# A change to a kernel

A Trainium2 kernel in raw Bass. Each change is traced through the code before it is run; then its result is given, and at the end why.

## The inputs

From the reference program:

~~~python
kernel_name = 'mk_cond_seq_d2_seqx_r4_2cb022'
~~~

The reference program's inputs, by name, type and shape:

~~~text
x: float32 [128, 64, 256]
cond_1024: float32 [128, 256]
mask_BxS_bf1: bool [128, 64]
L0_cond_g1_w: float32 [256, 256]
L0_cond_g1_b: float32 [256]
L0_cond_b1_w: float32 [256, 256]
L0_cond_b1_b: float32 [256]
L0_cond_a1_w: float32 [256, 256]
L0_cond_a1_b: float32 [256]
L0_cond_g2_w: float32 [256, 256]
L0_cond_g2_b: float32 [256]
L0_cond_b2_w: float32 [256, 256]
L0_cond_b2_b: float32 [256]
L0_cond_a2_w: float32 [256, 256]
L0_cond_a2_b: float32 [256]
L0_cond_ln1_g: float32 [256]
L0_cond_ln1_b: float32 [256]
L0_cond_ln2_g: float32 [256]
L0_cond_ln2_b: float32 [256]
L0_cond_qkv_w: float32 [256, 768]
L0_cond_qkv_b: float32 [768]
L0_cond_proj_w: float32 [256, 256]
L0_cond_proj_b: float32 [256]
L0_cond_fc1_w: float32 [256, 1024]
L0_cond_fc1_b: float32 [1024]
L0_cond_fc2_w: float32 [1024, 256]
L0_cond_fc2_b: float32 [256]
L1_cond_wq: float32 [256, 256]
L1_cond_bq: float32 [256]
L1_cond_wk: float32 [256, 256]
L1_cond_bk: float32 [256]
L1_cond_wv: float32 [256, 256]
L1_cond_bv: float32 [256]
L1_cond_wo: float32 [256, 256]
L1_cond_bo: float32 [256]
L1_cond_ln1_g: float32 [256]
L1_cond_ln1_b: float32 [256]
L1_cond_ada1_w: float32 [256, 512]
L1_cond_ada1_b: float32 [512]
L1_cond_ln2_g: float32 [256]
L1_cond_ln2_b: float32 [256]
L1_cond_ada2_w: float32 [256, 512]
L1_cond_ada2_b: float32 [512]
L1_cond_ff_w1: float32 [256, 1024]
L1_cond_ff_b1: float32 [1024]
L1_cond_ff_w2: float32 [1024, 256]
L1_cond_ff_b2: float32 [256]
~~~

## The kernel

This version passes the check below. Parts that the changes do not touch are left out, as marked.

~~~python
from contextlib import ExitStack
import concourse.bass as bass
from concourse import mybir
F32 = mybir.dt.float32
F32R = mybir.dt.float32r
U8 = mybir.dt.uint8
ALU = mybir.AluOpType
ACT = mybir.ActivationFunctionType
AX = mybir.AxisListType
P = 128
NB, S, D = 128, 64, 256
H, HD = 16, 16
FF = 4 * D
KC = D // P
MC = FF // P
TILE = 512
G = TILE // P
TB = TILE // S
NT = NB * S // TILE
# ... lines 20 to 27 left out
W_QKV, W_PROJ = 0, KC * 3 * D
W_FF1 = W_PROJ + KC * D
W_FF2 = W_FF1 + KC * FF
W_ALL = W_FF2 + MC * D
BY_WEIGHTS = ((0, 0), (1, 0), (0, 1))
BY_TOKENS = ((0, 0), (0, 1), (1, 0))
def build(nc, t, out):
    ctx = ExitStack()
    with ctx:
# ... lines 37 to 40 left out
        def sem(name):
            return ctx.enter_context(nc.semaphore(name))
        x_tiles = t["x"].rearrange("b s d -> (b s) d").rearrange("(t g p) d -> t p g d", g=G, p=P)
        mid = nc.dram_tensor("mid", [NB * S, D], F32, kind="Internal").ap()
        mid_tiles = mid.rearrange("(t g p) d -> t p g d", g=G, p=P)
        out_tiles = out.rearrange("b s d -> (b s) d").rearrange("(t g p) d -> t p g d", g=G, p=P)
        gates = [nc.dram_tensor(f"gates{n}", [NB, D], F32, kind="Internal").ap() for n in range(2)]
        gbias = [nc.dram_tensor(f"gated_bias{n}", [NB, D], F32, kind="Internal").ap() for n in range(2)]
        gate_tiles = [g.rearrange("(t g b) d -> t b g d", g=G, b=2) for g in gates]
        gbias_tiles = [g.rearrange("(t g b) d -> t b g d", g=G, b=2) for g in gbias]
        mask_rows = nc.dram_tensor("mask_rows", [NB, S], F32, kind="Internal").ap()
        mask_tiles = mask_rows.rearrange("(t b) s -> t (b s)", b=TB)
        wgt = [sb("wgt_hi", [P, W_ALL], F32R), sb("wgt_lo", [P, W_ALL], F32R)]
        TE = G * D
        raw = sb("w_raw", [P, 2 * TE])
        def tokens(ap):
            return ap.rearrange("p (g d) -> p g d", g=G)
        x_buf = sb("x_in", [P, TE])
        x_in = tokens(x_buf[:, :])
        res_buf = sb("x_res", [P, TE])
        x_res = tokens(res_buf[:, :])
        zn_buf = sb("zn", [P, TE])
        zn = tokens(zn_buf[:, :])
        wm = sb("x1_bias", [P, 2 * TE])
        x1b, x1m = tokens(wm[:, 0:TE]), tokens(wm[:, TE:2 * TE])
        gate_buf = sb("gates", [P, 3 * TE])
        gate1, gbias1, gate2 = (tokens(gate_buf[:, n * TE:(n + 1) * TE]) for n in range(3))
        rot = sb("rotation", [P, 3 * TE])
        rot_sin, rot_swap, rot_sum = (rot[:, n * TE:(n + 1) * TE].rearrange("p (r n) -> p r n", r=KC) for n in range(3))
# ... lines 70 to 73 left out
        qpad = [sb(f"q_pad{n}", [P, KC, 2, 2, NX, S], F32R) for n in range(2)]
# ... lines 75 to 85 left out
        bo_bc = sb("bo_bc", [P, D])
        b2_bc = sb("b2_bc", [P, D])
        qk_bias = sb("qk_bias", [P, 2, 2 * KC])
        v_bias = sb("v_bias", [P, 2, NX])
        b1_col = sb("b1_col", [P, 2, MC])
# ... lines 91 to 101 left out
        nb2 = sb("nb2", [P, G])
        minus_half = sb("minus_half", [P, G])
        rtab = sb("rtab", [P, 2, S])
        mrow = sb("mrow", [P, TILE], F32R)
        mean_w = sb("mean_w", [P, P], F32R)
# ... lines 107 to 113 stand in the diff
        mask01 = exps[:, 0, 0:2 * S].rearrange("p (a s) -> p a s", a=2)
        mask_add = exps[:, 0, 2 * S:3 * S]
        bias_rows = exps[:, 1, :].rearrange("p (n d) -> p n d", n=2)
        cond_sb = hact[:, 0, 0:D]
        gate_row = hact[0:1, 1, :].rearrange("p (n d) -> p n d", n=2)
        gate_rows = hact[:, 1, :].rearrange("p (n d) -> p n d", n=2)
        gbias_rows = hact[:, 0, :].rearrange("p (n d) -> p n d", n=2)
        A = [bank("A0"), bank("A1")]
        B = [bank("B0"), bank("B1")]
        C = bank("C")
# ... lines 124 to 130 stand in the diff
        mask_out, w_lo_v, bias_rows_in = sem("mask_out"), sem("w_lo_values"), sem("bias_rows_in")
        sem_ident, pad_zero, consts_ready, v_blank = sem("ident_ready"), sem("pad_zero"), sem("consts_ready"), sem("v_blank")
        w_hi, w_lo = [sem(f"w_hi{n}") for n in range(4)], [sem(f"w_lo{n}") for n in range(4)]
        pe_cond, cond_turned, pe_mods, mod_done = sem("pe_cond"), sem("cond_turned"), sem("pe_mods"), sem("mod_done")
        mask_made, pe_mask, mask_turned = sem("mask_made"), sem("pe_mask"), sem("mask_turned")
        pe_gates, gates_tanh, gates_made, rows_out = sem("pe_gates"), sem("gates_tanh"), sem("gates_made"), sem("rows_out")
        x_loaded, xres_loaded, x_stored, x1_moved = sem("x_loaded"), sem("xres_loaded"), sem("x_stored"), sem("x1_moved")
        gate1_in, gate2_in, gbias2_in, mrow_in = sem("gate1_in"), sem("gate2_in"), sem("gbias2_in"), sem("mrow_in")
        spread_in = [sem("spread_in0"), sem("spread_in1")]
        swapped = [sem(f"swapped{i}") for i in range(4)]
        ln1_st, ln1_ag, ln1_chain, ln1_rstd, xn_ready = (sem("ln1_st"), sem("ln1_ag"), sem("ln1_chain"), sem("ln1_rstd"),
                                                         sem("xn_ready"))
        mod1_ready, mod2_ready = sem("mod1_ready"), sem("mod2_ready")
        pe_yt, y_scaled, y_aff, y_hi, y_lo = sem("pe_yt"), sem("y_scaled"), sem("y_aff"), sem("y_hi"), sem("y_lo")
        pe_qk, qk_hi, qk_lo = sem("pe_qk"), sem("qk_hi"), sem("qk_lo")
        rot_sined, rot_cosed, rot_added, rot_lo = sem("rot_sined"), sem("rot_cosed"), sem("rot_added"), sem("rot_lo")
        pe_v, v_moved, v_ones = sem("pe_v"), sem("v_moved"), sem("v_ones")
        pe_s, s_max, s_sub, s_exp = sem("pe_s"), sem("s_max"), sem("s_sub"), sem("s_exp")
        pe_pt, pt_moved = sem("pe_pt"), sem("pt_moved")
        pe_pv, pv_rden, pv_norm = sem("pe_pv"), sem("pv_rden"), sem("pv_norm")
        pe_ot, ot_hi, ot_lo = sem("pe_ot"), sem("ot_hi"), sem("ot_lo")
        pe_proj, proj_gated, proj_read, xres_ready = sem("pe_proj"), sem("proj_gated"), sem("proj_read"), sem("xres_ready")
        ln2_st, ln2_ag, ln2_chain, ln2_rstd, zn_ready = (sem("ln2_st"), sem("ln2_ag"), sem("ln2_chain"), sem("ln2_rstd"),
                                                         sem("zn_ready"))
        x1b_ready = sem("x1b_ready")
        pe_zt, z_scaled, z_aff, z_hi, z_lo = sem("pe_zt"), sem("z_scaled"), sem("z_aff"), sem("z_hi"), sem("z_lo")
        pe_f1, gelu, h_hi, h_lo, pe_f2 = sem("pe_f1"), sem("gelu"), sem("h_hi"), sem("h_lo"), sem("pe_f2")
        f2_gated, f2_read = sem("f2_gated"), sem("f2_read")
        sp_passed, dve_passed, pool_passed = sem("sp_passed"), sem("dve_passed"), sem("pool_passed")
# ... lines 160 to 162 left out
        def known(u):
            return isinstance(u, int)
# ... lines 165 to 167 left out
        def wait_apart(eng, passed, *waits):
            for semaphore, count in waits:
                if not (known(count) and count <= 0):
                    eng.wait_ge(semaphore, count)
                    eng.sem_inc(passed, 1)
# ... lines 173 to 175 left out
        def qkv_piece(kind, region, turned):
            if kind == "v":
                return region[:, W_QKV:W_PROJ].rearrange("p (k n) -> p k n", k=KC)[:, :, 2 * D:3 * D]
            k, x = int(kind[2]), int(kind[3])
            part = region[:, W_QKV + k * 3 * D:W_QKV + k * 3 * D + 2 * D]
# ... lines 181 to 183 left out
        W_AT = (None, slice(W_PROJ, W_FF1), slice(W_FF1, W_FF2), slice(W_FF2, W_ALL))
        def ff_piece(n, region, q):
            if n == 2:
                return region.rearrange("p (k n) -> p k n", k=KC)[:, :, 2 * q * P:2 * (q + 1) * P]
            return region[:, 2 * q * D:2 * (q + 1) * D]
        def w_source(n, layer):
            if n < 2:
                return raw[:, :] if n == 0 else raw[:, W_PROJ:W_FF1]
            return (w_raw, w_raw1)[layer][n - 1]
        def by_group(ap):
            return ap.rearrange("p (g n) -> p g n", g=G)
        def by_seq(ap):
            return ap.rearrange("p (b s) -> p b s", s=S)
# ... lines 197 to 202 left out
        def value_views(pair, b, h):
            dst = vb[h * S:(h + 1) * S, 4 * pair + b:4 * pair + b + 3:2, :].rearrange(
                "p g (n e) -> p g n e", e=2 * VB)[:, :, :, h * VB:h * VB + HD]
            src = B[pair][b * S:(b + 1) * S, :].rearrange("p (g n h d) -> p g n h d", g=2, h=2, d=HD)[:, :, :, h, :]
            return dst, src
        def ones_view(h, lo, n):
            return vb[h * S:(h + 1) * S, lo:lo + n, :].rearrange("p b (n e) -> p b n e", e=2 * VB)[:, :, :, h * VB + HD]
# ... lines 210 to 238 left out
        def _(sp):
            w = [{k[8:]: v for k, v in t.items() if k.startswith(f"L{n}_cond_")} for n in range(2)]
            def ld(done, dst, src, **kw):
                sp.dma_start(dst, src, **kw).then_inc(done, 16)
            def rows(m):
                return m.rearrange("(k p) n -> p k n", p=P)
            def row(vec):
                return vec.rearrange("(o n) -> o n", o=1)
            def ld_column(done, dst, vec, p=P):
                ld(done, dst, vec.rearrange("(c p) -> p c", p=p), allow_slow_non_contiguous=True)
# ... lines 249 to 253 left out
            def projection(layer, proj_w):
                for c in range(KC):
                    ld(w_in[1], raw[c * half:(c + 1) * half, W_PROJ:W_FF1].rearrange("r (x n) -> r x n", x=NX),
                       proj_w[c * P:(c + 1) * P, :].rearrange("(x r) n -> r x n", x=NX))
            def qk_columns(layer, vecs):
                width = 2 * KC // len(vecs)
                for j in range(NJ):
                    for x in range(NX):
                        for n, vec in enumerate(vecs):
                            ld(bias_in[layer], qk_bias[32 * j + x:32 * (j + 1):NX, layer, n * width:(n + 1) * width],
# ... lines 264 to 271 left out
            qkv = raw[:, W_QKV:W_PROJ].rearrange("p (k n) -> p k n", k=KC)
            def begin():
                ld(cond_in, cond_sb, t["cond_1024"])
                ld(x_loaded, x_in, x_tiles[0])
                for n, m in enumerate(("g1", "b1")):
                    ld(mods_in[0], mod_raw[n], rows(w[0][m + "_w"]))
                columns(cols_in[0], 0, 0, [w[0]["g1_b"], w[0]["b1_b"]])
                ld(mask_in, mask_u8[:, :], t["mask_BxS_bf1"])
                ld(w_in[0], qkv, rows(w[0]["qkv_w"]))
                for n, m in enumerate(("a1", "a2")):
                    ld(gates_in, mod_raw[4 + n], rows(w[0][m + "_w"]))
                    ld(gates_in, gate_row[:, n, :], row(w[0][m + "_b"]))
                for n, m in enumerate(("g2", "b2")):
                    ld(mods_in[1], mod_raw[2 + n], rows(w[0][m + "_w"]))
                qk_columns(0, [w[0]["qkv_b"][0:2 * D]])
                projection(0, w[0]["proj_w"])
                ld(bias_rows_in, bias_rows[:, 0, :], w[0]["proj_b"].partition_broadcast(P))
                ld(bias_rows_in, bias_rows[:, 1, :], w[0]["fc2_b"].partition_broadcast(P))
# ... lines 290 to 308 stand in the diff
                qk_columns(1, [w[1]["bq"], w[1]["bk"]])
            def layer_weights():
                other_columns(1, w[1]["bv"], w[1]["ff_b1"])
                ld(bias_in[1], bo_bc[:, :], w[1]["bo"].partition_broadcast(P))
                ld(bias_in[1], b2_bc[:, :], w[1]["ff_b2"].partition_broadcast(P))
                ld(bias_in[1], rtab[:, :, :], t["rotary"])
                sp.wait_ge(w_lo[0], 1)
                sp.wait_ge(w_lo_v, 1)
                sp.wait_ge(w_lo[1], 1)
                for n, m in enumerate("qkv"):
                    ld(w_in[0], qkv[:, :, n * D:(n + 1) * D], rows(w[1]["w" + m]))
                projection(1, w[1]["wo"])
            def spread_keys(tile, g):
                wait_apart(sp, sp_passed, (pe_s, upto(tile, 2 * G, 2 * g - 2)))
                n = g % 2
                for j in range(NJ):
                    r = slice(32 * j, 32 * (j + 1))
# ... lines 326 to 328 left out
            def spread_queries(tile, g):
                wait_apart(sp, sp_passed, (pe_s, upto(tile, 2 * G, 2 * g - 2)))
# ... lines 331 to 335 left out
            def swap(tile, i):
                wait_apart(sp, sp_passed, (rot_sined, upto(tile - NT, 4, i + 1)), (rot_added, upto(tile - NT, 4, i - 1)))
                for e in range(2):
                    for x in range(NX):
                        sp.dma_start(rot_swap[2 * e + x:P:4, i % KC, :], rot_sin[2 * (1 - e) + x:P:4, i % KC, :])\
                          .then_inc(swapped[i], 16)
            def gated_bias(u):
                wait_apart(sp, sp_passed, (x1_moved, upto(u, 16, 0)))
                for h in range(2):
# ... lines 345 to 367 stand in the diff
                if c == 0:
                    for h in range(2):
                        sp.dma_start(gate2[h * S:(h + 1) * S, :, :], gate_tiles[1][u - 1, h].partition_broadcast(S))\
                          .then_inc(gate2_in, 16)
                if c is not None:
                    wait_apart(sp, sp_passed, (x1b_ready, upto(u, 1, 0)), (x_stored, upto(u - 1, 16, 0)))
                    sp.dma_start(x1m, x1b).then_inc(x1_moved, 16)
                if n is not None:
                    wait_apart(sp, sp_passed, (pe_yt, upto(u + 1, 2, 2)))
                    if n == 1:
                        wait_apart(sp, sp_passed, (x_stored, upto(u + 2 - NT, 16, 16)))
# ... lines 379 to 381 left out
                if known(u) and u == NT:
                    wait_apart(sp, sp_passed, (w_lo[1], 2), (w_lo[0], 2), (proj_read, upto(NT, G, 0)))
                    ld(w_in[2], w_source(2, 1).rearrange("p (k n) -> p k n", k=KC), rows(w[1]["ff_w1"]))
                    ld(w_in[3], w_source(3, 1).rearrange("p (k n) -> p k n", k=MC), rows(w[1]["ff_w2"]))
                if a == 1:
                    swap(u + 1, 0)
                    swap(u + 1, 1)
                    swap(u + 1, 2)
                    wait_apart(sp, sp_passed, (pe_s, upto(u + 1, 2 * G, 0)))
                    sp.dma_start(mrow[:, :].bitcast(F32), mask_tiles[u + 1 - NT].partition_broadcast(P))\
                      .then_inc(mrow_in, 16)
                    swap(u + 1, 3)
# ... lines 394 to 399 stand in the diff
                        wait_apart(sp, sp_passed, (pad_zero, 4))
                    spread_keys(u + 1, 0)
                    if not (known(u) and u == -1):
                        spread_keys(u + 1, 1)
                    wait_apart(sp, sp_passed, (qk_hi, upto(u + 1, 4, 4)), low_done(u + 1, a, 4))
                    spread_queries(u + 1, 0)
                    if known(u) and u == -1:
# ... lines 407 to 413 stand in the diff
                if known(u) and u == NT - 2:
                    layer_weights()
            program(sp, begin, second, third, step)
            sp.wait_ge(x_stored, 16 * 2 * NT)
        @block.gpsimd
        def _(pool):
# ... lines 420 to 434 left out
            def second():
                pass
            def third():
                pass
# ... lines 439 to 447 left out
            def second_rstd(tile, g):
                one = slice(g, g + 1)
# ... lines 450 to 456 left out
            def hidden_low(tile, m):
                await_(pool, pe_f2, upto(tile, MC, m - 1))
                pool.wait_ge(h_hi, upto(tile, MC, m + 1))
                pool.tensor_tensor(hb[1][:, m % 2, :], hact[:, m % 2, :], hb[0][:, m % 2, :].bitcast(F32),
                                   ALU.subtract).then_inc(h_lo, 1)
            def bias_of(bias):
                return bias[:, :].rearrange("p (o d) -> p o d", o=1).to_broadcast([P, G, D])
# ... lines 464 to 472 left out
            def residual_bias(tile, layer):
                pool.wait_ge(xres_loaded, upto(tile, 16, 16))
                if layer == 0:
                    pool.wait_ge(gate1_in, upto(tile, 64, 64))
                    pool.tensor_tensor(x_res, x_res, gbias1, ALU.add).then_inc(xres_ready, 1)
# ... lines 478 to 480 left out
            def ones_columns(tile, pair):
# ... lines 482 to 484 left out
                for h in range(2):
                    src = maskT[h * S:(h + 1) * S, bass.ds((tile - NT) * TB + 4 * pair, 4)]
                    pool.tensor_copy(ones_view(h, 4 * pair, 4), src.rearrange("p (b o) -> p b o", o=1)
                                     .to_broadcast([S, 4, H // 2])).then_inc(v_ones, 1)
# ... lines 489 to 499 left out
            def step(u, n, a, b, c, p):
                if c is not None:
                    second_rstd(u - 1, G - 1)
                if p is not None:
                    hidden_low(u - 2, MC - 2)
                if c is not None:
                    x1_bias(u - 1, c)
                if p is not None:
                    hidden_low(u - 2, MC - 1)
# ... lines 509 to 548 left out
        def _(act):
            def high_piece(n, layer, q):
                act.wait_ge(w_in[n], 16 * (1 + layer))
                if layer == 1 and n == 2:
                    act.wait_ge(pe_f1, upto(NT - 1, MC, 2 * q + 2))
                elif layer == 1:
                    act.wait_ge(pe_f2, upto(NT - 1, MC, 2 * q + 2))
                nc.scalar.copy(ff_piece(n, wgt[0][:, W_AT[n]], q), ff_piece(n, w_source(n, layer), q)).then_inc(w_hi[n], 1)
            def high_weights(n, layer):
                act.wait_ge(w_in[n], 16 * ((1, 2)[n] if layer == 0 else 4))
# ... lines 559 to 564 left out
            def begin():
                first_norm(0)
                high_weights(0, 0)
                act.wait_ge(mod_done, 8)
                first_columns(0, 0)
            def second():
                pass
            def third():
                pass
# ... lines 574 to 595 left out
            def second_high(tile, pair):
                act.wait_ge(z_aff, upto(tile, 2, pair + 1))
                await_(act, pe_f1, upto(tile, MC, 0))
# ... lines 599 to 622 left out
            def hidden(tile, layer, m):
                act.wait_ge(pe_f1, upto(tile, MC, m + 1))
                await_(act, h_lo, upto(tile, MC, m - 1))
                nc.scalar.activation(hact[:, m % 2, :], C[:, :], ACT.Gelu, bias=b1_col[:, layer, m:m + 1]).then_inc(gelu, 1)
            def hidden_high(tile, m):
                act.wait_ge(gelu, upto(tile, MC, m + 1))
                await_(act, pe_f2, upto(tile, MC, m - 1))
# ... lines 630 to 643 left out
            def step(u, n, a, b, c, p):
                if known(u) and u == NT - 1:
                    act.wait_ge(bias_in[1], NBIAS[1])
                if p is not None:
                    hidden(u - 2, p, MC - 1)
                    hidden_high(u - 2, MC - 1)
# ... lines 650 to 662 left out
                if known(u) and u == NT + 1:
                    high_piece(2, 1, 3)
                    high_piece(3, 1, 2)
# ... lines 666 to 674 left out
                if known(u) and u == NT + 1:
                    high_piece(3, 1, 3)
                if c is not None:
                    hidden(u - 1, c, 0)
                if b is not None:
                    high_heads(u, b, 1)
                if c is not None:
                    hidden_high(u - 1, 0)
# ... lines 683 to 691 stand in the diff
                    second_norm(u, 0)
                if a is not None:
                    first_high(u + 1, 1)
                if known(u) and u == -1:
                    act.wait_ge(pe_gates, 1)
                    nc.scalar.activation(hact[:, 1, :], C[:, :], ACT.Tanh).then_inc(gates_tanh, 1)
                    high_weights(1, 0)
# ... lines 699 to 706 stand in the diff
                    exponential(u, 2, 1)
# ... lines 708 to 720 stand in the diff
                    high_qk(u + 1, 0, 1)
                if b is not None:
                    move_probs(u, 2, 1)
# ... lines 724 to 730 stand in the diff
                    exponential(u, 3, 0)
                if a == 0:
                    high_qk(u + 1, 0, 2)
                if b is not None:
                    high_heads(u, b, 2)
# ... lines 736 to 740 left out
                if a == 0:
                    high_qk(u + 1, 0, 3)
                if known(u) and u == NT:
                    high_piece(2, 1, 0)
                    high_piece(2, 1, 1)
# ... lines 746 to 752 stand in the diff
                    high_qk(u + 1, 1, 2)
# ... lines 754 to 760 stand in the diff
                    high_qk(u + 1, 1, 3)
                if a is not None:
                    values(u + 1, 0)
# ... lines 764 to 769 stand in the diff
                    high_piece(3, 1, 0)
                if a is not None:
                    values(u + 1, 1)
                if c is not None:
                    hidden(u - 1, c, 6)
# ... lines 775 to 778 left out
                if known(u) and u == NT:
                    high_piece(3, 1, 1)
                    high_piece(2, 1, 2)
                if known(u) and u == NT - 2:
                    act.wait_ge(mod_done, 32)
# ... lines 784 to 786 left out
                if known(u) and u == 0:
                    act.wait_ge(mod_done, 16)
# ... lines 789 to 792 left out
        def _(pe):
# ... lines 794 to 803 left out
            def modulations(dst, scale_w, shift_w):
                for k, src in enumerate((scale_w, shift_w)):
                    for c in range(KC):
                        for q in range(KC):
                            ins = nc.tensor.matmul(dst[:, (2 * k + c) * P:(2 * k + c + 1) * P],
                                                   src[:, q, c * P:(c + 1) * P], condT[:, q, :],
                                                   start=(q == 0), stop=(q == KC - 1))
                ins.then_inc(pe_mods, 1)
            def begin():
# ... lines 813 to 818 left out
                pe.wait_ge(mods_in[0], 16 * 2)
                modulations(Dk[0], mod_raw[0], mod_raw[1])
            def gate_products():
# ... lines 822 to 826 left out
                for n in range(2):
                    dst = C[:, n * D:(n + 1) * D]
# ... lines 829 to 832 left out
            def second():
                pe.wait_ge(mods_in[1], 16 * 2)
                modulations(Dk[1], mod_raw[2], mod_raw[3])
# ... lines 836 to 858 left out
            def queries_keys(tile, layer, i, attn):
                c, keys = i % KC, i < KC
                if i == 0:
                    if known(tile) and tile % NT == 0:
                        pe.wait_ge(w_lo[0], layer + 1)
                    pe.wait_ge(y_hi, upto(tile, 2, 2))
                    pe.wait_ge(y_lo, upto(tile, 2, 1))
                elif attn is None:
                    pass
                elif i == 1:
# ... lines 869 to 871 left out
                product(qk_bank(i)[:, :], [(w(W_QKV, 3 * D, k, D * keys + c * P, P), [yb[q][:, k, :] for q in range(2)])
                                           for k in range(KC)], BY_WEIGHTS,
                        (y_lo, upto(tile, 2, 2)) if i == 0 else None).then_inc(pe_qk, 1)
            def values(tile, layer, pair, attn):
# ... lines 876 to 881 left out
                for g in (2 * pair, 2 * pair + 1):
                    ins = product(B[pair][:, (g % 2) * D:(g % 2 + 1) * D],
                                  [([yb[p][:, k, g * P:(g + 1) * P] for p in range(2)], w(W_QKV, 3 * D, k, 2 * D, D))
                                   for k in range(KC)], BY_TOKENS)
                ins.then_inc(pe_v, 1)
            def scores(u, layer, g, b, a):
# ... lines 888 to 896 left out
                s = slice((2 * g + b) * S, (2 * g + b + 1) * S)
                for c in range(KC):
                    dst = A[b][:, c * 256:(c + 1) * 256]
                    for p, q in BY_WEIGHTS:
                        ins = nc.tensor.matmul(dst, qpad[g % 2][:, c, p, b, :, :].rearrange("p x s -> p (x s)"),
                                               kpad[g % 2][:, c, q, :, b * S:(b + 1) * S], start=(p, q) == (0, 0),
                                               stop=layer == 0 and (p, q) == BY_WEIGHTS[-1])
                    if layer == 1:
                        row = mrow[:, s].rearrange("p (o s) -> p o s", o=1).to_broadcast([P, NJ, S])
# ... lines 906 to 934 left out
            def turn_heads(u, g, c):
                if g > 0:
                    pe.wait_ge(proj_read, upto(u, G, g))
                elif c is not None:
# ... lines 939 to 943 left out
            def project(u, g):
                if g == 0 and known(u) and u % NT == 0:
                    pe.wait_ge(w_lo[1], u // NT + 1)
                pe.wait_ge(ot_hi, upto(u, 8, 2 * g + 2))
                pe.wait_ge(ot_lo, upto(u, 8, 2 * g + 2))
                product(E[:, D:2 * D], [([ot[p][:, x, :] for p in range(2)], w(W_PROJ, D, x, 0, D)) for x in range(NX)],
                        BY_TOKENS).then_inc(pe_proj, 1)
            def hidden(tile, m):
                if known(tile) and tile % NT == 0 and m % 2 == 0:
                    pe.wait_ge(w_lo[2], 4 * (tile // NT) + m // 2 + 1)
                if m == 0:
                    pe.wait_ge(z_hi, upto(tile, 2, 2))
                await_(pe, gelu, upto(tile, MC, m))
                product(C[:, :], [(w(W_FF1, FF, k, m * P, P), [zb[q][:, k, :] for q in range(2)]) for k in range(KC)],
                        BY_WEIGHTS, (z_lo, upto(tile, 2, 2)) if m == 0 else None).then_inc(pe_f1, 1)
            def back(tile, m):
                if known(tile) and tile % NT == 0 and m % 2 == 0:
                    pe.wait_ge(w_lo[3], 4 * (tile // NT) + m // 2 + 1)
                if known(tile) and tile == 0 and m == 0:
                    pe.wait_ge(mod_done, 32)
                if m == 0:
                    await_(pe, f2_read, upto(tile, 2, 0))
                pe.wait_ge(h_hi, upto(tile, MC, m + 1))
                for parts in (BY_TOKENS[:2], BY_TOKENS[2:]):
                    if parts == BY_TOKENS[2:]:
                        pe.wait_ge(h_lo, upto(tile, MC, m + 1))
                    for g in range(G):
                        for p, q in parts:
                            ins = nc.tensor.matmul(Dk[g // 2][:, (g % 2) * D:(g % 2 + 1) * D],
                                                   hb[p][:, m % 2, g * P:(g + 1) * P], w_slice(q, W_FF2, D, m, 0, D),
                                                   start=m == 0 and g % 2 == 0 and (p, q) == (0, 0),
                                                   stop=m == MC - 1 and (p, q) == (1, 0), skip_group_check=True)
                ins.then_inc(pe_f2, 1)
            def step(u, n, a, b, c, p):
# ... lines 978 to 983 left out
                if p is not None:
                    back(u - 2, MC - 2)
# ... lines 986 to 994 left out
                if p is not None:
                    back(u - 2, MC - 1)
# ... lines 997 to 1016 left out
                    hidden(u - 1, 1)
                if b is not None:
                    project(u, 1)
                if c is not None:
# ... lines 1021 to 1026 stand in the diff
                    hidden(u - 1, 3)
                if b is not None:
                    turn_probs(u, 2, 0, a)
                if a is not None:
                    queries_keys(u + 1, a, 1, b)
# ... lines 1032 to 1052 left out
                    weigh_values(u, b, 3, 0)
                if c is not None:
                    hidden(u - 1, 4)
                if b is not None:
                    turn_probs(u, 3, 1, a)
# ... lines 1058 to 1067 stand in the diff
                    weigh_values(u, b, 3, 1)
                if c is not None:
                    back(u - 1, 4)
                if b is not None:
                    turn_heads(u, 3, c)
# ... lines 1073 to 1083 left out
        def _(dve):
            def low_weights(n, layer):
                dve.wait_ge(w_hi[n], layer + 1)
                if n == 0:
# ... lines 1088 to 1090 left out
                    ins.then_inc(w_lo[0], 1)
                else:
                    nc.vector.tensor_tensor(wgt[1][:, W_AT[n]], w_source(n, layer), wgt[0][:, W_AT[n]].bitcast(F32),
                                            ALU.subtract).then_inc(w_lo[n], 1)
# ... lines 1095 to 1097 left out
            def low_piece(n, layer, q):
                dve.wait_ge(w_hi[n], 4 * layer + q + 1)
                nc.vector.tensor_tensor(ff_piece(n, wgt[1][:, W_AT[n]], q), ff_piece(n, w_source(n, layer), q),
                                        ff_piece(n, wgt[0][:, W_AT[n]], q).bitcast(F32), ALU.subtract).then_inc(w_lo[n], 1)
            def modulations(layer, n):
                done = 16 * layer + 8 * n
                for c in range(KC):
                    s_psum, t_psum = Dk[n][:, c * P:(c + 1) * P], Dk[n][:, (2 + c) * P:(3 + c) * P]
                    scale, shift = mod[:, layer, n, c, 0, :], mod[:, layer, n, c, 1, :]
                    nc.vector.tensor_scalar(scale, s_psum, mod_col[:, layer, n, 0, c:c + 1], 1.0, ALU.add, ALU.add)\
                        .then_inc(mod_done, 1)
                    nc.vector.tensor_scalar(shift, t_psum, mod_col[:, layer, n, 1, c:c + 1], None, ALU.add)\
                        .then_inc(mod_done, 1)
                    dve.wait_ge(mod_done, done + 2)
                    nc.vector.scalar_tensor_tensor(out=shift, in0=scale, scalar=ln_col[:, layer, n, 1, c:c + 1], in1=shift,
                                                   op0=ALU.mult, op1=ALU.add).then_inc(mod_done, 1)
                    nc.vector.tensor_scalar(scale, scale, ln_col[:, layer, n, 0, c:c + 1], None, ALU.mult)\
                        .then_inc(mod_done, 1)
                    done += 4
            def begin():
# ... lines 1118 to 1130 left out
                dve.wait_ge(cols_in[0], 16 * 4)
                dve.wait_ge(pe_mods, 1)
                modulations(0, 0)
            def gate_parts():
# ... lines 1135 to 1138 left out
                for n in range(2):
                    nc.vector.tensor_scalar(gate_rows[:, n, :], gate_rows[:, n, :], GATE, None, ALU.mult)\
                        .then_inc(gates_made, 1)
                dve.wait_ge(gates_made, 2)
                for n in range(2):
# ... lines 1144 to 1149 stand in the diff
            def first_statistics(tile):
                dve.wait_ge(x_loaded, upto(tile, 16, 16))
                for g in range(G):
                    nc.vector.bn_stats(st1[:, g, :], x_in[:, g, :]).then_inc(ln1_st, 1)
            def first_aggregate(tile):
# ... lines 1155 to 1157 left out
            def scale_turned(tile, n, pair, src, turned, ready, done):
                view = src[:, :].rearrange("p (c b s) -> p c b s", c=KC, s=S)
                part = mod_tile[:, n, :, 0, 4 * pair:4 * pair + 4].rearrange("p c (b o) -> p c b o", o=1)\
                    .to_broadcast([P, KC, 4, S])
# ... lines 1162 to 1164 left out
            def shift_turned(tile, n, pair, src, scaled, done):
                view = src[:, :].rearrange("p (c b s) -> p c b s", c=KC, s=S)
                part = mod_tile[:, n, :, 1, 4 * pair:4 * pair + 4].rearrange("p c (b o) -> p c b o", o=1)\
                    .to_broadcast([P, KC, 4, S])
# ... lines 1169 to 1194 left out
            def turned_by(tile, i, dst, which, done):
# ... lines 1196 to 1198 left out
                nc.vector.scalar_tensor_tensor(out=by_seq(dst[:, c, :]), in0=by_seq(qk_bank(i)[:, :]),
                                               scalar=qk_bias[:, 1, col:col + 1],
                                               in1=rtab[:, which:which + 1, :].to_broadcast([P, TB, S]),
# ... lines 1202 to 1211 left out
            def maximum(u, g, b):
                dve.wait_ge(pe_s, upto(u, 2 * G, 2 * g + b + 1))
                nc.vector.tensor_reduce(mx[:, b, :], A[b][:, :].rearrange("p (h k) -> p h k", k=S), AX.X, ALU.max)\
                    .then_inc(s_max, 1)
            def subtract(u, g, b):
                dve.wait_ge(s_max, upto(u, 2 * G, 2 * g + b + 1))
                await_(dve, pe_pt, upto(u, 2 * G, 2 * g + b - 1))
                nc.vector.tensor_tensor(exps[:, b, :].rearrange("p (h k) -> p h k", k=S),
                                        A[b][:, :].rearrange("p (h k) -> p h k", k=S),
                                        mx[:, b, :].rearrange("p (h o) -> p h o", o=1).to_broadcast([P, 8, S]),
# ... lines 1222 to 1228 left out
            def normalise_heads(u, g, b):
                await_(dve, pe_ot, upto(u, G, g))
                dve.wait_ge(pv_rden, upto(u, 2 * G, 2 * g + b + 1))
                for x in range(NX):
                    p = slice(x * 64, x * 64 + 64)
# ... lines 1234 to 1243 left out
            def gate_heads(u, g):
                dve.wait_ge(pe_proj, upto(u, G, g + 1))
                if g == 0:
                    dve.wait_ge(gate1_in, upto(u, 64, 64))
                nc.vector.tensor_tensor(E[:, D:2 * D], E[:, D:2 * D], gate1[:, g, :], ALU.mult).then_inc(proj_gated, 1)
            def residual(u, layer, g):
# ... lines 1250 to 1255 left out
                nc.vector.tensor_tensor(x_res[:, g, :], E[:, D:2 * D], x_res[:, g, :], ALU.add).then_inc(proj_read, 1)
# ... lines 1257 to 1262 left out
            def gate_output(tile, h):
                dve.wait_ge(pe_f2, upto(tile, MC, MC))
                dve.wait_ge(gate2_in, upto(tile, 32, 32))
                acc = Dk[h][:, :].rearrange("p (g d) -> p g d", g=2)
                nc.vector.tensor_tensor(acc, acc, gate2[:, 2 * h:2 * h + 2, :], ALU.mult).then_inc(f2_gated, 1)
            def output(tile, layer, h):
                if layer == 0:
                    dve.wait_ge(f2_gated, upto(tile, 2, h + 1))
                else:
                    dve.wait_ge(pe_f2, upto(tile, MC, MC))
                dve.wait_ge(x1_moved, upto(tile, 16, 16))
                acc = Dk[h][:, :].rearrange("p (g d) -> p g d", g=2)
                part = x1m[:, 2 * h:2 * h + 2, :]
                nc.vector.tensor_tensor(part, acc, part, ALU.add).then_inc(f2_read, 1)
            def step(u, n, a, b, c, p):
# ... lines 1278 to 1291 left out
                if c is not None:
                    z_low(u - 1, 0)
                if known(u) and u == NT:
                    low_weights(1, 1)
                if b is not None:
# ... lines 1297 to 1306 stand in the diff
                    reciprocals(u, 0, 1)
                if c is not None:
                    z_scale(u - 1, 1)
                if b is not None:
# ... lines 1311 to 1321 stand in the diff
                    output(u - 2, p, 0)
                if c is not None:
                    z_low(u - 1, 1)
                if p == 0:
                    gate_output(u - 2, 1)
# ... lines 1327 to 1369 left out
                    dve.wait_ge(bias_in[0], NBIAS[0])
                if b is not None:
                    second_aggregate(u, 1)
                if known(u) and u == NT + 1:
                    low_piece(2, 1, 3)
# ... lines 1375 to 1390 stand in the diff
                    sine(u + 1, 1)
                    cosine(u + 1, 1)
                if b is not None:
                    reciprocals(u, 2, 0)
                    normalise_heads(u, 2, 0)
# ... lines 1396 to 1419 left out
                    residual(u, b, 2)
                    reciprocals(u, 3, 0)
                    second_statistics(u, 2)
                    normalise_heads(u, 3, 0)
                    second_aggregate(u, 2)
# ... lines 1425 to 1430 stand in the diff
                    low_heads(u, b, 3)
                if b == 0:
                    gate_heads(u, 3)
                if b is not None:
# ... lines 1435 to 1443 stand in the diff
                    low_piece(2, 1, 0)
                    low_piece(2, 1, 1)
                    low_piece(3, 1, 0)
                    low_piece(3, 1, 1)
                    low_piece(2, 1, 2)
            program(dve, begin, second, third, step)
_INS = ["x", "cond_1024", "mask_BxS_bf1"] + [
    "L0_cond_" + n for n in ("g1_w", "g1_b", "b1_w", "b1_b", "a1_w", "a1_b", "g2_w", "g2_b", "b2_w", "b2_b", "a2_w",
                             "a2_b", "ln1_g", "ln1_b", "ln2_g", "ln2_b", "qkv_w", "qkv_b", "proj_w", "proj_b", "fc1_w",
                             "fc1_b", "fc2_w", "fc2_b")] + [
    "L1_cond_" + n for n in ("wq", "bq", "wk", "bk", "wv", "bv", "wo", "bo", "ln1_g", "ln1_b", "ada1_w", "ada1_b",
                             "ln2_g", "ln2_b", "ada2_w", "ada2_b", "ff_w1", "ff_b1", "ff_w2", "ff_b2")]
def rotary_table():
    import numpy as np
    inv = np.float32(1.0) / np.float32(10000.0) ** (np.arange(ROT, dtype=np.float32) / np.float32(ROT))
    angle = np.arange(S, dtype=np.float32)[:, None] * inv[None, :].astype(np.float32)
# ... lines 1460 to 1463 left out
def kernel(**inputs):
# ... lines 1465 to 1475 left out
    out = nc.dram_tensor("out", (NB, S, D), F32, kind="ExternalOutput").ap()
# ... lines 1477 to 1479 left out
~~~

## The check

Each version is built for the chip and then run in the instruction-level simulator with its race detector on. The run must end, and the outputs must be finite and agree with the reference within bounds. A version can fail by a data race, a semaphore race, a deadlock, NaN or inf, wrong values, a read of memory that it has not written, or a refusal by the build. The simulator fills memory that was never written with NaN and refuses most reads of bytes that still belong to an earlier tile. The race detector takes semaphore waits and drains, with what follows from them, as order. Queue order serves between TensorE's matmuls and transposes, except in the row-tile case below; on another engine it does not order a compute instruction's write after an earlier compute instruction's read, whatever the distance. It also counts as data races, when nothing orders them, two engines on one PSUM bank and 32-partition quadrant, reads included; two matmuls from different row tiles of one tiling mode into one bank and quadrant; and two Pool instructions in which different Q7 cores both read or both write the same 16 partitions, the cores being counted from each operand's start partition. A wait on an engine's compute instruction covers its earlier compute instructions. Most reads of SBUF or PSUM bytes last written under another tensor's name are refused, padding included.

## Change 1, to the kernel above

~~~diff
--- before.py
+++ after.py
@@ -107,7 +107,7 @@
         mask_u8 = sb("mask_u8", [P, S], U8)
         maskT = sb("maskT", [P, NB])
         condT = sb("condT", [P, KC, NB])
-        w_raw = [raw[:, :], rot[:, 0:2 * TE], wm[:, :]]
+        w_raw = [raw[:, :], wm[:, :], rot[:, 0:2 * TE]]
         w_raw1 = [raw[:, :], raw[:, :], gate_buf[:, 0:2 * TE]]
         mod_raw = [gate_buf[:, n * KC * D:(n + 1) * KC * D].rearrange("p (k n) -> p k n", k=KC) for n in range(6)]
         ada_raw = [buf.rearrange("p (k n) -> p k n", k=KC) for buf in (rot[:, 2 * TE:3 * TE], gate_buf[:, 2 * TE:3 * TE])]
@@ -124,7 +124,7 @@
         Dk = [bank("D0"), bank("D1")]
         E = bank("E")
         cond_in, mask_in, gates_in = sem("cond_in"), sem("mask_in"), sem("gates_in")
-        mods_in = [sem("mods1_in"), sem("mods2_in"), sem("ada_in")]
+        mods_in = [sem("mods1_in"), sem("mods2_in"), sem("ada1_in"), sem("ada2_in")]
         w_in = [sem("w_qkv_in"), sem("w_proj_in"), sem("w_ff1_in"), sem("w_ff2_in")]
         cols_in = [sem("cols1_in"), sem("cols2_in"), sem("ada_cols_in")]
         bias_in = [sem("bias0_in"), sem("bias1_in")]
@@ -290,19 +290,25 @@
                 other_columns(0, w[0]["qkv_b"][2 * D:3 * D], w[0]["fc1_b"])
                 columns(cols_in[1], 0, 1, [w[0]["g2_b"], w[0]["b2_b"]])
             def second():
-                ld(w_in[3], w_raw[2].rearrange("p (k n) -> p k n", k=MC), rows(w[0]["fc2_w"]))
+                pass
+            def gate_rows_out():
                 sp.wait_ge(gates_made, 4)
                 for n in range(2):
                     ld(rows_out, gates[n], gate_rows[:, n, :])
                     ld(rows_out, gbias[n], gbias_rows[:, n, :])
-                sp.wait_ge(rows_out, 64)
-                sp.wait_ge(pe_mods, 2)
-            def modulation_weights():
-                ld(w_in[2], w_raw[1].rearrange("p (k n) -> p k n", k=KC), rows(w[0]["fc1_w"]))
+            def later_weights():
                 sp.wait_ge(pe_gates, 1)
                 for n in range(2):
-                    ld(mods_in[2], ada_raw[n], rows(w[1][f"ada{n + 1}_w"]))
+                    ld(mods_in[2 + n], ada_raw[n], rows(w[1][f"ada{n + 1}_w"]))
                     columns(cols_in[2], 1, n, [w[1][f"ada{n + 1}_b"][D:2 * D], w[1][f"ada{n + 1}_b"][0:D]])
+                    if n == 0:
+                        ld(w_in[2], w_raw[1].rearrange("p (k n) -> p k n", k=KC), rows(w[0]["fc1_w"]))
+                ld(w_in[3], w_raw[2].rearrange("p (k n) -> p k n", k=MC), rows(w[0]["fc2_w"]))
+            def first_gate(u):
+                for h in range(2):
+                    r = slice(h * S, (h + 1) * S)
+                    sp.dma_start(gate1[r, :, :], gate_tiles[0][u, h].partition_broadcast(S)).then_inc(gate1_in, 16)
+                    sp.dma_start(gbias1[r, :, :], gbias_tiles[0][u, h].partition_broadcast(S)).then_inc(gate1_in, 16)
             def third():
                 sp.wait_ge(pe_mods, 4)
             def layer_columns():
@@ -345,23 +351,24 @@
                     sp.dma_start(x1b[h * S:(h + 1) * S, :, :], gbias_tiles[1][u, h].partition_broadcast(S))\
                       .then_inc(gbias2_in, 16)
             def step(u, n, a, b, c, p):
-                if b == 0:
+                if b == 0 and not (known(u) and u == 0):
                     wait_apart(sp, sp_passed, (proj_read, upto(u, G, 0)))
-                    for h in range(2):
-                        r = slice(h * S, (h + 1) * S)
-                        sp.dma_start(gate1[r, :, :], gate_tiles[0][u, h].partition_broadcast(S)).then_inc(gate1_in, 16)
-                        sp.dma_start(gbias1[r, :, :], gbias_tiles[0][u, h].partition_broadcast(S)).then_inc(gate1_in, 16)
+                    first_gate(u)
                 if known(u) and u == 0:
                     wait_apart(sp, sp_passed, (pad_zero, 4))
                 if b is not None:
                     spread_keys(u, 2)
                     spread_queries(u, 2)
+                    if known(u) and u == 0:
+                        sp.wait_ge(rows_out, 64)
+                        sp.wait_ge(pe_mods, 2)
+                        first_gate(0)
                     wait_apart(sp, sp_passed, (zn_ready, upto(u, G, 0)), (x1b_ready, upto(u, 1, 0)))
                     sp.dma_start(x_res, tokens_of(u, b)).then_inc(xres_loaded, 16)
                     spread_keys(u, 3)
                     spread_queries(u, 3)
                 if known(u) and u == 0:
-                    modulation_weights()
+                    later_weights()
                 if p is not None:
                     wait_apart(sp, sp_passed, (f2_read, upto(u - 1, 2, 0)))
                     sp.dma_start(mid_tiles[u - 2] if p == 0 else out_tiles[u - 2 - NT], x1m).then_inc(x_stored, 16)
@@ -394,6 +401,7 @@
                 if known(u) and u == -1:
                     wait_apart(sp, sp_passed, (mask_made, 3))
                     ld(mask_out, mask_rows, mask_add)
+                    gate_rows_out()
                 if a is not None:
                     wait_apart(sp, sp_passed, (qk_hi, upto(u + 1, 4, KC)), low_done(u + 1, a, KC))
                     if known(u) and u == -1:
@@ -407,7 +415,7 @@
                         spread_keys(u + 1, 1)
                     spread_queries(u + 1, 1)
                 if known(u) and u == 0:
-                    wait_apart(sp, sp_passed, (w_lo[3], 4))
+                    wait_apart(sp, sp_passed, (w_lo[2], 4))
                     gated_bias(0)
                 if known(u) and u == 1:
                     layer_columns()
@@ -683,9 +691,6 @@
                 if c is not None:
                     hidden(u - 1, c, 1)
                     hidden_high(u - 1, 1)
-                elif known(u) and u == 0:
-                    high_piece(3, 0, 0)
-                    high_piece(3, 0, 1)
                 if a is not None:
                     first_high(u + 1, 0)
                 if b is not None:
@@ -699,8 +704,6 @@
                     act.wait_ge(bias_in[0], NBIAS[0])
                 if c is not None:
                     hidden(u - 1, c, 2)
-                elif known(u) and u == 0:
-                    high_piece(3, 0, 2)
                 if b is not None:
                     exponential(u, 2, 0)
                     second_norm(u, 1)
@@ -708,13 +711,13 @@
                 if c is not None:
                     hidden_high(u - 1, 2)
                 elif known(u) and u == 0:
-                    high_piece(3, 0, 3)
+                    high_piece(2, 0, 0)
                 if a == 0:
                     high_qk(u + 1, 0, 0)
                 if c is not None:
                     hidden(u - 1, c, 3)
                 elif known(u) and u == 0:
-                    high_piece(2, 0, 0)
+                    high_piece(2, 0, 1)
                 if b is not None:
                     move_probs(u, 2, 0)
                 if a == 0:
@@ -724,7 +727,7 @@
                 if c is not None:
                     hidden_high(u - 1, 3)
                 elif known(u) and u == 0:
-                    high_piece(2, 0, 1)
+                    high_piece(2, 0, 2)
                 if a == 1:
                     high_qk(u + 1, 1, 0)
                 if b is not None:
@@ -746,7 +749,8 @@
                 if c is not None:
                     hidden(u - 1, c, 4)
                 elif known(u) and u == 0:
-                    high_piece(2, 0, 2)
+                    high_piece(2, 0, 3)
+                    high_piece(3, 0, 0)
                 if b is not None:
                     move_probs(u, 3, 1)
                 if a == 1:
@@ -754,7 +758,8 @@
                 if c is not None:
                     hidden_high(u - 1, 4)
                 elif known(u) and u == 0:
-                    high_piece(2, 0, 3)
+                    high_piece(3, 0, 1)
+                    high_piece(3, 0, 2)
                 if b is not None:
                     second_norm(u, 2)
                 if a == 1:
@@ -764,6 +769,8 @@
                 if c is not None:
                     hidden(u - 1, c, 5)
                     hidden_high(u - 1, 5)
+                elif known(u) and u == 0:
+                    high_piece(3, 0, 3)
                 if b is not None:
                     high_heads(u, b, 3)
                 if known(u) and u == NT:
@@ -1021,6 +1028,10 @@
                     back(u - 1, 0)
                     hidden(u - 1, 2)
                     back(u - 1, 1)
+                if known(u) and u == 0:
+                    pe.wait_ge(mod_done, 16)
+                    pe.wait_ge(mods_in[2], 16)
+                    modulations(Dk[0], ada_raw[0][:, :, D:2 * D], ada_raw[0][:, :, 0:D])
                 if a is not None:
                     queries_keys(u + 1, a, 0, b)
                 if c is not None:
@@ -1058,10 +1069,8 @@
                 if a is not None:
                     values(u + 1, a, 0, b)
                 if known(u) and u == 0:
-                    pe.wait_ge(mods_in[2], 16 * 2)
-                    pe.wait_ge(mod_done, 16)
-                    for n in range(2):
-                        modulations(Dk[n], ada_raw[n][:, :, D:2 * D], ada_raw[n][:, :, 0:D])
+                    pe.wait_ge(mods_in[3], 16)
+                    modulations(Dk[1], ada_raw[1][:, :, D:2 * D], ada_raw[1][:, :, 0:D])
                 if c is not None:
                     hidden(u - 1, 5)
                 if b is not None:
@@ -1144,6 +1153,9 @@
                     nc.vector.tensor_tensor(gbias_rows[:, n, :], gate_rows[:, n, :], bias_rows[:, n, :], ALU.mult)\
                         .then_inc(gates_made, 1)
             def second():
+                dve.wait_ge(cols_in[1], 16 * 4)
+                dve.wait_ge(pe_mods, 2)
+                modulations(0, 1)
                 dve.wait_ge(mask_out, 16)
             def third():
                 pass
@@ -1297,10 +1309,6 @@
                     subtract(u, 1, 0)
                     maximum(u, 1, 1)
                     subtract(u, 1, 1)
-                if known(u) and u == 0:
-                    dve.wait_ge(cols_in[1], 16 * 4)
-                    dve.wait_ge(pe_mods, 2)
-                    modulations(0, 1)
                 if b is not None:
                     reciprocals(u, 0, 0)
                     normalise_heads(u, 0, 0)
@@ -1311,11 +1319,6 @@
                     normalise_heads(u, 0, 1)
                 if c is not None:
                     z_shift(u - 1, 1)
-                if known(u) and u == 1:
-                    dve.wait_ge(cols_in[2], 16 * 8)
-                    for n in range(2):
-                        dve.wait_ge(pe_mods, 3 + n)
-                        modulations(1, n)
                 if p == 0:
                     gate_output(u - 2, 0)
                 if p == 1:
@@ -1375,16 +1378,21 @@
                     low_piece(3, 1, 2)
                     low_piece(3, 1, 3)
                 if known(u) and u == 0:
-                    low_piece(3, 0, 0)
+                    dve.wait_ge(cols_in[2], 16 * 8)
+                    dve.wait_ge(pe_mods, 3)
+                    modulations(1, 0)
+                if known(u) and u == 1:
                     low_piece(3, 0, 1)
+                    low_piece(3, 0, 2)
+                    low_piece(3, 0, 3)
                 if a == 0:
                     low_qk(u + 1, 0)
                 if known(u) and u == 0:
-                    low_piece(3, 0, 2)
+                    low_piece(2, 0, 0)
                 if a == 0:
                     low_qk(u + 1, 1)
                 if known(u) and u == 0:
-                    low_piece(3, 0, 3)
+                    low_piece(2, 0, 1)
                 if a == 1:
                     sine(u + 1, 0)
                     cosine(u + 1, 0)
@@ -1425,6 +1433,12 @@
                 if n is not None:
                     first_statistics(u + 2)
                     first_aggregate(u + 2)
+                if known(u) and u == 0:
+                    low_piece(2, 0, 2)
+                    low_piece(2, 0, 3)
+                    low_piece(3, 0, 0)
+                    dve.wait_ge(pe_mods, 4)
+                    modulations(1, 1)
                 if b is not None:
                     reciprocals(u, 3, 1)
                     normalise_heads(u, 3, 1)
@@ -1435,9 +1449,6 @@
                     residual(u, b, 3)
                     second_statistics(u, 3)
                     second_aggregate(u, 3)
-                if known(u) and u == 0:
-                    for q in range(MC // 2):
-                        low_piece(2, 0, q)
                 if known(u) and u == NT - 2:
                     low_weights(0, 1)
                 if known(u) and u == NT:
~~~

### Trace

1. The hunks, in order.
- `w_raw`: layer-0 fc1 staging moves to `wm`, fc2 staging to `rot[:, 0:2*TE]`.
- `mods_in`: `ada_in` splits into `ada1_in` and `ada2_in`.
- SP: `second()` is emptied. The new `gate_rows_out`, `later_weights` and `first_gate` appear. The waits `rows_out 64` and `pe_mods 2` leave `second()`.
- SP `step`: for u=0 the gate1 load moves behind `spread_queries(0, 2)` with those two waits.
- SP u=-1: `gate_rows_out()` follows the mask store.
- SP u=0: `gated_bias(0)` waits on `w_lo[2] >= 4` instead of `w_lo[3]`.
- ACT u=0: `high_piece` order becomes (2,0..3), then (3,0..3).
- PE u=0: the ada modulations split. `Dk[0]` runs early with `mod_done 16` and `mods_in[2] 16`; `Dk[1]` runs later with `mods_in[3] 16`.
- DVE: `modulations(0, 1)` moves into `second()`.
- DVE: `modulations(1, n)` moves from u=1 to u=0, n=0 mid-step and n=1 late.
- DVE `low_piece`: (2,0,0..3) and (3,0,0) run in u=0; (3,0,1..3) run in u=1.

2. Semaphore counts. `mods_in[2]` and `mods_in[3]` each get one DMA of 16, and each is waited at 16. `cols_in[2]` still gets both `columns` calls and is waited at `16 * 8`, the full total. `pe_mods` is 1 in begin, 2 in second, 3 for `Dk[0]` and 4 for `Dk[1]`, which matches DVE's waits of 3 and 4. `mod_done` runs 8, 16, 24, 32 in DVE order (0,0), (0,1), (1,0), (1,1), consistent with `done = 16*layer + 8*n`. `w_hi[2]` and `w_hi[3]` still count 1 to 4 in piece order. One semaphore is added.

3. `wm` as fc1 staging. It holds 2*TE = 2048 columns and KC*FF = 2048, so it fits. SP writes it in `later_weights` at u=0, and no tile has used `x1b` or `x1m` before then. The next writer is `gated_bias(0)` into `x1b`, behind `w_lo[2] >= 4`. `low_piece(2,0,q)` waits `w_hi[2] >= q+1`, so all ACT and DVE reads of `wm` are covered. The `x1m` write comes later on SP, after the same wait, which closes this item.

4. `rot[:, 0:2*TE]` as fc2 staging (MC*D = 2048 columns). Its readers are ACT `high_piece(3,0,q)` in u=0, DVE `low_piece(3,0,0)` late in u=0 and DVE `low_piece(3,0,1..3)` mid u=1. The next writers of `rot` are in layer 1. `sine` on DVE writes `rot_sin`; SP `swap` writes `rot_swap` after `rot_sined`; and `w_raw1` does not use `rot`. These writes come some 14 steps later. Is the same-engine read-then-write ordered? DVE waits on `pe_f2` for tile 0 and later tiles, and PE's `back(0, 6)` waited `w_lo[3] >= 4`. The chain therefore covers the reads, and no race follows.

5. DMA into `ada_raw[1]` (`gate_buf[:, 2*TE:3*TE]`, which is `mod_raw[4..5]` and later `gate2`). It is issued after `pe_gates >= 1`, as before, so the gate matmuls have finished reading. PE reads it in u=0 (`pe_mods` 4). `gate2` is written in SP step u=1 (`c == 0`). The printed guard is `third(): sp.wait_ge(pe_mods, 4)`, unchanged, and `pe_mods` 4 still arrives within u=0. SP u=1 also waits on counts reached only after PE has passed that point. The placement of `third` inside `program` is left out.

6. `first_gate(0)` overwrites `gate1` and `gbias1`, which are `gate_buf[0:2048]` or `mod_raw[0..3]`. The PE readers finish at `pe_mods` 1 and 2, and the DMA is behind `pe_mods >= 2`. Its DRAM sources are behind `rows_out >= 64`, the full count of four stores. `gated_bias(0)` and the gate2 load come later on SP, so they inherit that wait. The dropped wait `(proj_read, upto(0, G, 0))` is 0 and was skipped anyway. `gate1_in` still reaches 64 for tile 0.

7. `gate_rows_out` at u=-1 waits `gates_made >= 4` before the spreads. The chain is PE `gate_products`, then ACT Tanh at u=-1 (ahead of `high_qk` in ACT's step), then DVE `gate_parts`. Does any of these need the spreads of tile 0? The spreads feed `scores`, which come later than the qk products. `mask_made 3` is already awaited at the same place. The call sites of `gate_products` and `gate_parts` are left out; the printed lines show no cycle.

8. The stores read `hact[:, 0..1]`, and ACT `hidden(0, 0)` rewrites `hact` in u=1. It waits `pe_f1 >= 1`. PE `hidden(0, 0)` waits `w_lo[2] >= 1`, which needs `w_in[2]`, and SP issues that DMA in `later_weights` after `rows_out >= 64`. The write-after-read is ordered through that chain.

9. PSUM `Dk[0]` and `Dk[1]`. PE's early write to `Dk[0]` waits `mod_done >= 16`, which covers DVE's reads of both banks from (0,0) and (0,1). The later write to `Dk[1]` follows that wait on the same sequencer. DVE reads `Dk[0]` after `pe_mods >= 3` while PE writes `Dk[1]`, a different bank. `back(0, 0)` waits `mod_done >= 32` before reusing the banks. In layer 0 at u=0, `c` and `p` are None, so nothing else touches `Dk`.

10. Is there a deadlock in u=0? PE blocks on `mods_in[2]` before `queries_keys(1, 0)`. SP issues that load after `spread_*(0, 3)`, which waits `pe_s >= 4`, and after the `x_res` load, whose waits are 0. PE's new wait sits after `project(0, 1)`, so the scores of groups 0 and 1 are done. `x_res` and gate1 are issued before `later_weights`. ACT `high_piece(2,0,0)` waits `w_in[2]`, which depends only on those SP waits. DVE mid u=0 waits `pe_mods >= 3` before `low_qk(1, 0)`; PE reaches that point without needing `low_qk`. DVE late waits `pe_mods >= 4`, issued after `values(1, 0)` and before `weigh_values(0, 3, 1)`. DVE's dependent `reciprocals(0, 3, 1)` follows, so the order is consistent.

11. DVE `low_piece(3,0,0)` needs ACT (3,0,0), placed before `move_probs(0,3,1)`; ACT needs nothing later from DVE for it. ACT (2,0,3) sits at the same place. SP's `w_lo[2] >= 4` at the end of its u=0 step comes after the spreads of tile 1's groups 0 and 1, and only `gated_bias(0)` follows it in that step, so DVE is not held up by it.

12. Steps u=1 and u=0 at their ends. PE `back(0, 0)` needs `w_lo[3] >= 1` from u=0. `back(0, 2)` needs 2, and it comes after `back(0, 1)`, `queries_keys(2, 0)` and `hidden(0, 3)`. DVE supplies 2 to 4 just before `low_qk(2, 0)`, after `second_aggregate(1, 1)`, which needs `project(1, 1)`, earlier on PE. No cycle appears. In DVE `second()`, `cols_in[1]` is loaded in SP begin and `pe_mods 2` comes from PE `second()`. ACT's `mod_done >= 16` at the end of u=0 is now met sooner.

13. The `mod` writes for layer 1 have no reader until NT-2, behind `mod_done >= 32`. Inside `modulations`, the final `scale` write follows the read of `scale` on DVE; that code is unchanged, and only its call sites move.

14. Weighing. No certain fault follows from the printed lines. The riskiest new access is the fc1 staging in `wm`, closed by `(w_lo[2], 4)` before `gated_bias(0)`. Next is `first_gate(0)` over `mod_raw`, closed by `pe_mods >= 2` and `rows_out >= 64`. A race or deadlock through the left-out call sites remains possible. The forecast is a pass.

Verdict before the run: it passes the check (chance of passing: 70 in 100).

### Result

The version passed the check. It also gave the right result on a Trainium2 chip.

## Why change 1 passed

A near version failed with a semaphore race:

~~~text
SemaphoreRace: PE (I-4508) waits for semaphore $105 ada_in >= 16, which can be met by SP (I-150) (incremented it to 16) and also by SP (I-156) (incremented it to 32): on hardware the wait may pass after either.
~~~

From that version to this one:

~~~diff
--- before.py
+++ after.py
@@ -108,5 +108,5 @@
         maskT = sb("maskT", [P, NB])
         condT = sb("condT", [P, KC, NB])
-        w_raw = [raw[:, :], rot[:, 0:2 * TE], wm[:, :]]
+        w_raw = [raw[:, :], wm[:, :], rot[:, 0:2 * TE]]
         w_raw1 = [raw[:, :], raw[:, :], gate_buf[:, 0:2 * TE]]
         mod_raw = [gate_buf[:, n * KC * D:(n + 1) * KC * D].rearrange("p (k n) -> p k n", k=KC) for n in range(6)]
@@ -125,5 +125,5 @@
         E = bank("E")
         cond_in, mask_in, gates_in = sem("cond_in"), sem("mask_in"), sem("gates_in")
-        mods_in = [sem("mods1_in"), sem("mods2_in"), sem("ada_in")]
+        mods_in = [sem("mods1_in"), sem("mods2_in"), sem("ada1_in"), sem("ada2_in")]
         w_in = [sem("w_qkv_in"), sem("w_proj_in"), sem("w_ff1_in"), sem("w_ff2_in")]
         cols_in = [sem("cols1_in"), sem("cols2_in"), sem("ada_cols_in")]
@@ -300,5 +300,5 @@
                 sp.wait_ge(pe_gates, 1)
                 for n in range(2):
-                    ld(mods_in[2], ada_raw[n], rows(w[1][f"ada{n + 1}_w"]))
+                    ld(mods_in[2 + n], ada_raw[n], rows(w[1][f"ada{n + 1}_w"]))
                     columns(cols_in[2], 1, n, [w[1][f"ada{n + 1}_b"][D:2 * D], w[1][f"ada{n + 1}_b"][0:D]])
                     if n == 0:
@@ -416,5 +416,5 @@
                     spread_queries(u + 1, 1)
                 if known(u) and u == 0:
-                    wait_apart(sp, sp_passed, (w_lo[3], 4))
+                    wait_apart(sp, sp_passed, (w_lo[2], 4))
                     gated_bias(0)
                 if known(u) and u == 1:
@@ -1070,5 +1070,5 @@
                     values(u + 1, a, 0, b)
                 if known(u) and u == 0:
-                    pe.wait_ge(mods_in[2], 16 * 2)
+                    pe.wait_ge(mods_in[3], 16)
                     modulations(Dk[1], ada_raw[1][:, :, D:2 * D], ada_raw[1][:, :, 0:D])
                 if c is not None:
~~~

The change splits the ada modulations on PE. `modulations(Dk[0], ada_raw[0]...)` now runs early and needs only the first ada load. In the near version both loads still went through `ld(mods_in[2], ada_raw[n], ...)`, and the early wait was `pe.wait_ge(mods_in[2], 16)`. The message names that wait: PE (I-4508) waits for `ada_in >= 16`, which SP (I-150) or SP (I-156) can meet. The ada1 and ada2 loads are the only printed increments of `ada_in`, 16 each, which matches the counts 16 and 32 in the message.

The deciding rule is in the message and in the Trainium skill, "DMA: Bandwidth & Descriptors". When two DMAs in flight share a semaphore, the later one's engine completions can fill the count before the earlier one has landed. PE could then read a stale `ada_raw[0]`.

The kernel before the change also shared `ada_in`, but it waited `16 * 2`, the full total, which only both loads can reach.

This version gives each load its own semaphore through `ld(mods_in[2 + n], ...)`. It waits `mods_in[2]` at 16 and `mods_in[3]` at 16, so each wait has one possible source. The other two differences from the near version, the swap in `w_raw` and the wait `(w_lo[2], 4)`, do not touch this semaphore. `cols_in[2]` stays shared, but it is waited at `16 * 8`, the count the passing kernel already used for both `columns` calls.

The trace in hindsight. Step 2 decided it: one DMA per ada semaphore, each waited at 16. It never named the shared-count race. One clause of step 10 is false as printed: the `w_in[2]` load does not depend only on the spread and `x_res` waits. On SP it also stands behind `pad_zero >= 4`, `rows_out >= 64`, `pe_mods >= 2` and `pe_gates >= 1`. The run ended, so these waits close no cycle and the step's conclusion holds.

Steps 5 and 7 rested on left-out call sites (`third`, `gate_products`, `gate_parts`). Step 2's full `cols_in[2]` total rested on the unprinted `columns`. Step 10's placing of the scores before PE's new wait and step 12's `second_aggregate` to `project` link rested on left-out lines. The pass settles the race and deadlock doubt of step 14 for the check, and the chip run gave the right result.

To carry over. When a change moves a consumer earlier so that it waits for only part of the DMAs on a shared semaphore, check that the waited count is the full total, or belongs to a semaphore that only one in-flight DMA increments, or that each increment the wait does not count is ordered after the wait or after the increments it counts.
